# A change to a kernel

A Trainium2 kernel in raw Bass. Each change is traced through the code before it is run; then its result is given, and at the end why.

## The inputs

From the reference program:

~~~python
kernel_name = 'mk_prb_d2_jaxref_r4_6b225a'
~~~

The reference program's inputs, by name, type and shape:

~~~text
L0_attn_x: float32 [2, 2048, 256]
L0_attn_c_attn_w: float32 [256, 768]
L0_attn_c_attn_b: float32 [768]
L0_attn_c_proj_w: float32 [256, 256]
L0_attn_c_proj_b: float32 [256]
L0_ffn_ln_g: float32 [256]
L0_ffn_ln_b: float32 [256]
L0_ffn_abel_w: float32 [256, 256]
L0_ffn_abel_b: float32 [256]
L0_ffn_gate_w_moe: float32 [256, 8]
L0_ffn_gate_b_moe: float32 [8]
L0_ffn_w1: float32 [8, 256, 1024]
L0_ffn_b1: float32 [8, 1024]
L0_ffn_w2: float32 [8, 1024, 256]
L0_ffn_b2: float32 [8, 256]
L0_ffn_gens: float32 [3, 256, 256]
L0_ffn_mix_w: float32 [512, 1]
L0_ffn_mix_b: float32 [1]
L1_attn_in_proj_w: float32 [1024, 256]
L1_attn_conv_w: float32 [512, 1, 4]
L1_attn_conv_b: float32 [512]
L1_attn_x_proj_w: float32 [48, 512]
L1_attn_dt_proj_w: float32 [512, 16]
L1_attn_dt_proj_b: float32 [512]
L1_attn_A_log: float32 [512, 16]
L1_attn_D: float32 [512]
L1_attn_out_proj_w: float32 [256, 512]
L1_ffn_weight: float32 [256, 256]
L1_ffn_alpha: float32 [1]
L1_ffn_bias: float32 [256]
~~~

## The kernel

This version passes the check below. Parts that the changes do not touch are left out, as marked.

~~~python
from contextlib import ExitStack
import concourse.bass as bass
from concourse import mybir
F32 = mybir.dt.float32
BF16 = mybir.dt.bfloat16
I32 = mybir.dt.int32
ALU = mybir.AluOpType
ACT = mybir.ActivationFunctionType
AX = mybir.AxisListType
ds = bass.ds
P = 128
B, S, D = 2, 2048, 256
T = B * S
NT = T // P
KD = D // P
H, HS = 16, 16
SCALE = float(HS) ** -0.5
E, DF = 8, 4 * D
# ... lines 19 to 21 left out
CH = 512
TPC = CH // P
NC = T // CH
CPB = S // CH
QT = S // P
HG = 4
# ... lines 28 to 33 stand in the diff
FULL = ROWS + 3
MASKED = -1e30
TAYLOR = 10
INNER = 2 * D
KI = INNER // P
NS = 16
# ... lines 40 to 43 left out
NBLK = TOPK * NT + E
BIG = [P, TPC, D]
NQ = NS // 4
class Chain:
    def __init__(self, eng, sem):
        self.eng, self.sem, self.base, self.turn, self.n = eng, sem, 0, 0, 0
    def enter(self, turn):
        self.base, self.n, self.turn = self.base + self.n, 0, turn
    def leave(self, turns, per):
        assert self.n == per, (self.n, per)
        self.base, self.turn, self.n = self.base + turns * per, 0, 0
    def mark(self, ins):
        ins.then_inc(self.sem, 1)
        self.n += 1
        return self.base + self.turn + self.n
    def link(self, ins):
        self.eng.wait_ge(self.sem, self.mark(ins))
    def straight(self):
        self.base, self.n = self.base + self.n, 0
# ... lines 63 to 122 left out
def build(nc, x, aw, ab, pw, pb, ln_g, ln_b, abel_w, abel_b, gate_w, gate_b, w1, b1, w2, b2, gens, gens_t,
          mix_w, mix_b, in_wt, conv_t, conv_b, xp_wt, dt_wt, dt_b, a_log, dd, out_wt, tern_wt, alpha, tern_b, out):
    with ExitStack() as ctx:
        ctx.enter_context(nc.allow_non_contiguous_dma(reason="vectors of a few hundred elements"))
        def sb(name, shape, dt=F32, at=ctx):
            return at.enter_context(nc.sbuf_tensor(name, shape, dt))
        def sem(name):
            return ctx.enter_context(nc.semaphore(name))
        def dram(name, shape, dt=F32):
            return nc.dram_tensor(name, shape, dt, kind="Internal").ap()
        def row(t):
            return t.rearrange("(a n) -> a n", a=1)
        def cols(t):
            return t.rearrange("(k p) -> p k", p=P)
        def rows(t):
            return t.rearrange("(t p) d -> p t d", p=P)
        def fat(t):
            return t.rearrange("(k p) n -> p k n", p=P)
        qk_d = dram("qk_parts", [3, 2, NG * GR, S], BF16)
        v_d = dram("v_rows", [T, D])
        xn_d = dram("xn_rows", [T, D])
# ... lines 144 to 151 left out
        ps = ctx.enter_context(nc.psum_tensor("ps", [P, 8, 512], F32))
        idf = sb("idf", [P, P])
        ones_r = sb("ones_r", [1, P])
# ... lines 155 to 172 left out
        wd = sb("wd", [P, NT, E], at=m0)
# ... lines 174 to 179 left out
        B2 = sb("B2", [E, D], at=m0)
        bpj = sb("bpj", [1, D], at=m0)
        wpj = sb("wpj", [P, KD, D], at=m0)
        m1 = ExitStack()
        X = sb("X", [P, NT, D], at=m1)
        XN = sb("XN", [P, NT, D], at=m1)
# ... lines 186 to 188 left out
        gt = sb("gt", [P, NROT, KD, D], at=m1)
        gb = sb("gb", [P, NROT, KD, D], at=m1)
        er = sb("er", [P, NROT, KD, D], at=m1)
        et = sb("et", [P, NROT, KD, D], at=m1)
        kid = sb("kid", [P, TAYLOR, KD, D], BF16, at=m1)
        nrm = sb("nrm", [P, 8], at=m1)
# ... lines 195 to 206 stand in the diff
        qf = sb("qf", [P, 2, CH], at=m1)
        qr = sb("qr", [P, CH], at=m1)
        q3 = sb("q3", [P, 4, 3, CH], BF16, at=m1)
        Vc = sb("Vc", [P, TPC, D], at=m1)
        ABc = sb("ABc", [P, TPC, D], at=m1)
        lgt = sb("lgt", [P, NT, E], at=m1)
        top = sb("top", [P, 6, NT, E], at=m1)
        tri = sb("tri", [P, P], at=m1)
        onet = sb("onet", [P, NT], at=m1)
        run = sb("run", [P, E, NT], at=m1)
        blk = sb("blk", [P, NBLK], at=m1)
        blki = sb("blki", [P, NBLK], I32, at=m1)
        ex = sb("ex", [P, 6, E], at=m1)
        exi = sb("exi", [P, 2, E], I32, at=m1)
# ... lines 221 to 224 left out
        W1 = sb("W1", [P, E, KD, DF], at=mw)
# ... lines 226 to 242 left out
        W2 = sb("W2", [P, E, KF, D], at=m4)
# ... lines 244 to 263 left out
        wdc = sb("wdc", [P, TPC, E], at=m3)
        wtc = sb("wtc", [P, TOPK, TPC], at=m3)
        wdT = sb("wdT", [E, CH], at=m3)
# ... lines 267 to 299 left out
        Ch = sb("Ch", [P, 6, 2, CH])
        xo = sb("xo", [P, TPC, D])
        s_phase = sem("s_phase")
        s_alone = sem("s_alone")
        c_dve, c_act, c_pool, s_const = sem("c_dve"), sem("c_act"), sem("c_pool"), sem("s_const")
        s_x, s_w, s_g = sem("s_x"), sem("s_w"), sem("s_g")
# ... lines 306 to 317 stand in the diff
        s_vl, s_vg = sem("s_vl"), sem("s_vg")
        s_full, s_free = sem("s_full"), sem("s_free")
        s_score, s_exp, s_pv = sem("s_score"), sem("s_exp"), sem("s_pv")
        s_md = sem("s_md")
        s_oT, s_aod = sem("s_oT"), sem("s_aod")
        s_mn, s_mr, s_mrow = sem("s_mn"), sem("s_mr"), [sem(f"s_mrow{i}") for i in range(CPB)]
# ... lines 324 to 344 left out
        def alone(eng):
            eng.sem_inc(s_alone, 1)
        x_t = x.rearrange("b (t p) d -> p (b t) d", p=P)
        out_t = out.rearrange("b (t p) d -> p (b t) d", p=P)
        @block.sync
        def _(sp):
            n = NT // 4
            for c in range(4):
# ... lines 353 to 359 stand in the diff
            sp.sem_inc(s_vd, 16)
            sp.sem_inc(s_ad, 16)
# ... lines 362 to 382 stand in the diff
                    sp.wait_ge(s_q3, n * 4 + (m + 1 + 1))
                    dst = qk_d[:, m // 2, :, :].rearrange("a r t -> r a t")[
                        ds(b * (2 * P) + (m % 2) * P, P), :, ds(c * CH, CH)]
                    sp.dma_start(dst, q3[:, m, :, :]).then_inc(s_qd, 16)
                sp.wait_ge(s_vc, n + 2)
# ... lines 388 to 394 stand in the diff
            sp.wait_ge(s_x2d, 16 * (NC + 1))
            sp.wait_ge(s_zd, 16 * (NBLK // 8))
            stage_end(sp, 2)
            def load_stack(g, par, w, part):
                half = slice(part * (S // 2), (part + 1) * (S // 2))
                for c in range(len(QPART)):
                    src = qk_d[(QPART, KPART)[w][c], w, ds(g * GR, GR), half].rearrange("(h d) t -> d h t", h=HG)
                    sp.dma_start((qs, ks)[w][c * HS:(c + 1) * HS, par, :, half], src).then_inc(s_qk[par][part], 16)
# ... lines 403 to 409 left out
            def batch_rows(t, g):
                return t.rearrange("(b t p) n -> b p t n", p=P, b=B)[g // GPB, :, :, ds((g % GPB) * GR, GR)]
# ... lines 412 to 419 left out
            def load_rows(c):
                sp.wait_ge(s_sent, c + 1)
                sp.dma_start(x2g[:, :, :], rows(x2_d)[:, ds(c * TPC, TPC), :]).then_inc(s_x2g, 16)
            def period(g, par, plan, base, more, stack):
                load_rows(g)
                if more:
# ... lines 426 to 442 left out
            sp.dma_start(tw[:, :, :], fat(tern_wt)).then_inc(s_tw, 16)
            sp.dma_start(alph[:, :], row(alpha).broadcast_to([P, 1])).then_inc(s_tw, 16)
            sp.dma_start(tb[:, :], row(tern_b)).then_inc(s_tw, 16)
            sp.dma_start(wpj[:, :, :], fat(pw)).then_inc(s_cw, 16)
            sp.dma_start(bpj[:, :], row(pb)).then_inc(s_cw, 16)
            sp.dma_start(B2[:, :], b2).then_inc(s_cw, 16)
            sp.dma_start(mixw[:, :, :], mix_w.rearrange("(a k n) c -> a k (n c)", a=1, k=2).broadcast_to([P, 2, D])).then_inc(s_cw, 16)
            sp.dma_start(mixb[:, :], row(mix_b).broadcast_to([P, 1])).then_inc(s_cw, 16)
            for dst, src in ((inw[:, :, :], fat(in_wt)), (cb[:, :], cols(conv_b)), (xpw[:, :, :], fat(xp_wt)), (dtw[2 * NS:, :], dt_wt),
                             (dtb[:, :], cols(dt_b)), (A[:, :, :], a_log.rearrange("(k p) n -> p k n", p=P)),
                             (Dv[:, :], cols(dd)), (outw[:, :, :], fat(out_wt))):
                sp.dma_start(dst, src).then_inc(s_lw, 16)
            for e in range(E):
# ... lines 456 to 458 left out
            with sp.Fori(0, NG // 2 - 1) as i:
# ... lines 460 to 467 left out
            for a in range(3):
                sp.dma_start(bt[32 * a:32 * a + E, :], b1).then_inc(s_b, 16)
            def load_block(i, par):
                sp.dma_start(xg[:, par, :], xs_d[ds(i * P, P), :]).then_inc(s_xg[par], 16)
            def store_block(i, par):
                sp.wait_ge(s_yb, i + 2)
                sp.dma_start(ys_d[ds(i * P, P), :], yb[:, par, :]).then_inc(s_ys[par], 16)
            sp.sem_inc(s_ys[0], 16)
            sp.sem_inc(s_ys[1], 16)
            load_block(0, 0)
            load_block(1, 1)
            for e in range(E):
                sp.dma_start(W2[:, e, :, :], w2[e, :, :].rearrange("(k p) f -> p k f", p=P)).then_inc(s_ew2, 16)
            with sp.Fori(0, NBLK // 2 - 1) as i:
# ... lines 482 to 490 left out
            def load_chunk(c, par):
                for k, src in enumerate((x_t, rows(xn_d), rows(ab_d), rows(at_d))):
                    sp.dma_start(inx[:, par, k, :, :], src[:, ds(c * TPC, TPC), :]).then_inc(s_ci[par], 16)
            def store_columns(c):
                sp.wait_ge(s_x1T, c + 1)
                sp.dma_start(x1T_d[:, :, ds(c * CH, CH)], x1T[:, :, :]).then_inc(s_x1d, 16)
            def store_rows(c):
                sp.wait_ge(s_res, c + 3)
                sp.dma_start(rows(x1_d)[:, ds(c * TPC, TPC), :], x1o[:, :, :]).then_inc(s_co, 16)
            load_chunk(0, 0)
            load_chunk(1, 1)
            sp.sem_inc(s_co, 16)
            sp.sem_inc(s_x1d, 16)
# ... lines 504 to 506 left out
            with sp.Fori(0, NC // 2 - 2) as i:
# ... lines 508 to 528 left out
            def finish(n):
                sp.dma_start(xo[:, :, :], rows(x1_d)[:, n * TPC:(n + 1) * TPC, :]).then_inc(s_xo, 16)
# ... lines 531 to 535 left out
            sp.dma_start(cwr[:, :, :], conv_t.rearrange("(a j) n -> a j n", a=1).broadcast_to([P, TAPS, INNER])).then_inc(s_cwr, 16)
            for n in range(2, NC):
                sp.wait_ge(s_jfull, JOB["z3", n - 2] + 1)
                load_columns(n)
                if n > 2:
                    finish(n - 3)
            for n in range(NC - 3, NC):
                finish(n)
            stage_end(sp, 6)
# ... lines 545 to 550 stand in the diff
            po.mark(pool.memset(mask_q[:, :], 0.0))
            po.mark(pool.memset(mask_k[:, :], 0.0))
            po.mark(pool.memset(kid[:, :, :, :], 0.0))
            pool.memset(ones_r[:, :], 1.0).then_inc(s_const, 1)
            pool.memset(ones_s[:, :], 1.0).then_inc(s_const, 1)
            po.settle()
            for m in (idf, idb):
                pool.affine_select(out=m[:, :], in_=m[:, :], compare_op=ALU.not_equal, fill=1.0, base=0,
                                   pattern=[[-1, P]], channel_multiplier=1).then_inc(s_const, 1)
            pool.affine_select(out=mask_q[:, :], in_=mask_q[:, :], compare_op=ALU.is_ge, fill=MASKED, base=0,
                               pattern=[[-1, P]], channel_multiplier=1).then_inc(s_const, 1)
            pool.affine_select(out=mask_k[:, :], in_=mask_k[:, :], compare_op=ALU.is_ge, fill=MASKED, base=0,
                               pattern=[[1, P]], channel_multiplier=-1).then_inc(s_const, 1)
            for k in range(TAYLOR):
                pool.affine_select(out=kid[:, k, :, :], in_=kid[:, k, :, :], compare_op=ALU.not_equal,
                                   fill=float(k + 1), base=0, pattern=[[P, KD], [-1, D]],
                                   channel_multiplier=1).then_inc(s_const, 1)
            stage_end(pool, 1)
            po.mark(pool.memset(onet[:, :], 1.0))
            po.link(pool.memset(tri[:, :], 1.0))
            po.mark(pool.affine_select(out=tri[:, :], in_=tri[:, :], compare_op=ALU.is_gt, fill=0.0, base=0,
                                       pattern=[[1, P]], channel_multiplier=-1))
            po.link(pool.iota(blki[:, :], pattern=[[1, NBLK]], base=0, channel_multiplier=0))
            pool.sem_inc(s_pos, 1)
# ... lines 575 to 579 left out
            def spread(g, par):
                pool.wait_ge(s_vl, (g + 1) * 16)
                alone(pool)
                pool.tensor_copy(vg[:, par, :, :, 0:HS], vl[:, :, :].rearrange("p t (h d) -> p t h d", h=HG)).then_inc(s_vg, 1)
            def scatter(c):
                pool.wait_ge(s_x2g, c * 16 + 16)
                alone(pool)
                po.link(pool.tensor_copy(sidx[:, :, :], slot[:, ds(c * TPC, TPC), :]))
                alone(pool)
# ... lines 589 to 593 left out
                pool.sem_inc(s_sent, 1)
            spread(0, 0)
            with pool.Fori(0, NG // 2 - 1) as i:
                po.enter(i * 2)
# ... lines 598 to 602 left out
                po.leave(NG // 2 - 1, 2)
# ... lines 604 to 610 left out
            for e in range(E):
# ... lines 612 to 614 left out
            pool.sem_inc(s_bz, 1)
            stage_end(pool, 4)
            def gather(c, par):
                alone(pool)
                po.link(pool.tensor_copy(gidx[:, par, :, :], slot[:, ds(c * TPC, TPC), :]))
                alone(pool)
# ... lines 621 to 631 left out
            with pool.Fori(0, NC // 2 - 1) as i:
                po.enter(i * 4)
# ... lines 634 to 637 left out
                po.leave(NC // 2 - 1, 4)
            base_sum(NC - 2, 0)
            base_sum(NC - 1, 1)
            po.straight()
            stage_end(pool, 5)
            po.mark(pool.memset(pick8[:, :, :], 0.0))
            po.mark(pool.memset(pickBC[:, :, :], 0.0))
            po.mark(pool.memset(fold[:, :, :], 1.0))
# ... lines 646 to 656 left out
            pool.sem_inc(s_pick8, 1)
            def series(m, step):
                p = dtx[:, m % 2, :, :]
                if step == 0:
# ... lines 661 to 663 left out
                    po.mark(pool.tensor_scalar(p, te[:, :, :], 1.0 / 3, -0.5, ALU.mult, ALU.add))
                if step == 1:
                    po.settle()
                    po.mark(pool.tensor_tensor(p, p, te[:, :, :], ALU.mult))
                if step == 2:
                    po.settle()
                    po.mark(pool.tensor_scalar(p, p, 1.0, None, ALU.add))
# ... lines 671 to 675 left out
            for k in range(NC * UNITS):
# ... lines 677 to 685 left out
                pool.tensor_tensor(Ch[:, k % 6, :, :], hh[:, k % 3, :, :], Cb[:, par:par + 1, :].broadcast_to([P, 2, CH]),
# ... lines 687 to 694 left out
        def _(act):
# ... lines 696 to 703 left out
            act.activation(gb[:, :, :, :], gt[:, :, :, :], ACT.Copy, scale=nrm[:, 1:2]).then_inc(s_scaled, 1)
            act.activation(er[:, :, :, :], ga[:, :, :, :], ACT.Copy, scale=nrm[:, 1:2]).then_inc(s_scaled, 1)
            for k in range(TAYLOR, 0, -1):
                for g in range(NROT):
                    act.wait_ge(s_hor, (TAYLOR - k) * NROT + g + 1)
                    act.activation(er[:, g, :, :], ps[:, g, :].rearrange("p (k n) -> p k n", k=KD), ACT.Copy,
                                   scale=1.0 / k).then_inc(s_hev, 1)
                if k == TAYLOR // 2:
                    deviation(0)
            for g in range(NROT):
                act.wait_ge(s_hor, TAYLOR * NROT + g + 1)
                act.activation(et[:, g, :, :], ps[:, 3 + g, :].rearrange("p (k n) -> p k n", k=KD), ACT.Copy).then_inc(s_hev, 1)
            squarings = act.value_load(nri[0:1, 2:3], min_val=1, max_val=200)
            with act.Fori(0, squarings) as i:
                for g in range(NROT):
                    act.wait_ge(s_sqp, i * NROT + (g + 1))
                    act.activation(er[:, g, :, :], ps[:, g, :].rearrange("p (k n) -> p k n", k=KD), ACT.Copy).then_inc(s_sqe, 1)
                    act.activation(et[:, g, :, :], ps[:, 3 + g, :].rearrange("p (k n) -> p k n", k=KD), ACT.Copy).then_inc(s_sqe, 1)
            deviation(1)
            act.wait_ge(s_fin, 1)
            act.activation(gb[:, 0, :, :], ps[:, 6, :].rearrange("p (k n) -> p k n", k=KD), ACT.Copy).then_inc(s_fev, 1)
# ... lines 725 to 748 stand in the diff
            act.sem_inc(s_exp, NE)
            act.sem_inc(s_oT, 1)
            def evict(g, qc, base, plan):
                act.wait_ge(s_pv, g * STEPS + (LAST_STEP[qc] + 1 + 2))
                before = [r for r, u in enumerate(ring_of(plan)) if u == ("back", qc - 1)]
                act.wait_ge(s_full, base + (before[0] + 1 if before else 0))
                act.activation(oT[:, :], ps[:, 7, :], ACT.Copy).then_inc(s_oT, 1)
            def exps(g, base, plan):
                for n, (h, qc, kt, q0) in enumerate(EU):
# ... lines 758 to 761 left out
                    if n % HG == HG - 1 and n // HG - 1 in LAST_STEP:
                        evict(g, EU[n - HG][1], base, plan)
                evict(g, CPB - 1, base, plan)
            with act.Fori(0, NG - 1) as g:
# ... lines 766 to 768 left out
            act.sem_inc(s_xgT, 1)
            act.sem_inc(s_gelu, 2)
# ... lines 771 to 777 left out
            def gelu(i, par):
                act.wait_ge(s_hid, i + 3)
                act.wait_ge(s_turn, i + 1)
                act.activation(hg[:, par, :], ps[:, 2 * par:2 * par + 2, :].rearrange("p a n -> p (a n)"), ACT.Gelu).then_inc(s_gelu, 1)
# ... lines 782 to 784 left out
            with act.Fori(0, NBLK // 2 - 1) as i:
# ... lines 786 to 795 left out
            def front_columns(c):
                act.wait_ge(s_ctp, c + 1)
                act.activation(atT[:, :, :], ps[:, 0:2, :], ACT.Copy).then_inc(s_cT, 1)
                act.activation(wdT[:, :], ps[0:E, 2, :], ACT.Copy).then_inc(s_cT, 1)
            def moe_columns(c):
                act.wait_ge(s_cmp, c + 1)
                act.activation(moT[:, :, :], ps[:, 0:2, :], ACT.Copy).then_inc(s_cmT, 1)
            def combine(c, more):
                act.wait_ge(s_cz, c + 1)
                act.activation(gate[:, 3, :], gate[:, 2, :], ACT.Sigmoid, bias=mixb[:, 0:1]).then_inc(s_cg, 1)
                if more:
# ... lines 807 to 809 left out
                if more:
# ... lines 811 to 813 left out
                act.activation(x1T[:, :, :], ps[:, 0:2, :], ACT.Copy).then_inc(s_x1T, 1)
            front_columns(0)
            moe_columns(0)
            with act.Fori(0, NC - 1) as c:
# ... lines 818 to 830 left out
            def take_xp(m):
                act.wait_ge(s_jfull, JOB["xp", m] + 1)
                act.activation(xps[:, :], ps[0:NX, 7, :], ACT.Copy).then_inc(s_jfree, 1)
# ... lines 834 to 847 left out
            def take_BC(m, w):
# ... lines 849 to 851 left out
                act.activation((Bb, Cb)[w][:, m % 2, :], ps[:, 7, :], ACT.Copy).then_inc(s_jfree, 1)
            def take_z(m, d):
                act.wait_ge(s_jfull, JOB[f"z{d}", m] + 1)
                act.activation(zs[:, m % 2, d, :], ps[:, 7, :], ACT.Copy).then_inc(s_jfree, 1)
# ... lines 856 to 900 left out
        def _(dve):
# ... lines 902 to 908 left out
            def statistics(k):
                v = [sm[:, 6 * k + j, :] for j in range(6)]
                dv.link(dve.tensor_tensor(v[0], st[:, :, 1], st[:, :, 4], ALU.add))
                dv.link(dve.tensor_tensor(v[1], st[:, :, 1], st[:, :, 4], ALU.subtract))
# ... lines 913 to 920 left out
            with dve.Fori(0, NT) as i:
                dv.enter(i)
                dv.mark(dve.bn_stats(st[:, ds(i, 1), :], X[:, ds(i, 1), :]))
                dv.leave(NT, 1)
            dv.settle()
            statistics(0)
            with dve.Fori(0, NT) as i:
                dv.enter(i * 2)
                dv.link(dve.tensor_scalar(XN[:, ds(i, 1), :], X[:, ds(i, 1), :], sm[:, 4, ds(i, 1)], sm[:, 5, ds(i, 1)],
                                          ALU.mult, ALU.add))
                dv.mark(dve.bn_stats(st[:, ds(i, 1), :], XN[:, ds(i, 1), :]))
                dv.leave(NT, 2)
            dv.settle()
            statistics(1)
            dve.sem_inc(s_q3, 1)
# ... lines 936 to 952 stand in the diff
                dve.wait_ge(s_qd, n * 64 + 64)
                for m in range(4):
                    dve.wait_ge(s_qf, n * 4 + (m + 3))
                    dv.link(dve.tensor_copy(q3[:, m, 0, :], qf[:, m % 2, :]))
                    dv.link(dve.tensor_tensor(qr[:, :], qf[:, m % 2, :], q3[:, m, 0, :], ALU.subtract))
# ... lines 958 to 969 stand in the diff
            dv.link(dve.memset(rank, 0.0))
            for e in range(E):
                big = lgt[:, :, e:e + 1]
                dv.mark(dve.tensor_tensor(tmp[:, :, 0:e + 1], big.broadcast_to([P, NT, e + 1]), lgt[:, :, 0:e + 1], ALU.is_gt))
                if e + 1 < E:
                    dv.mark(dve.tensor_tensor(tmp[:, :, e + 1:E], big.broadcast_to([P, NT, E - e - 1]), lgt[:, :, e + 1:E], ALU.is_ge))
                dv.settle()
                dv.link(dve.tensor_tensor(rank, rank, tmp, ALU.add))
            dv.mark(dve.tensor_scalar(s0, rank, 0.0, None, ALU.is_equal))
            dv.mark(dve.tensor_scalar(s1, rank, 1.0, None, ALU.is_equal))
            dv.settle()
            dv.link(dve.tensor_tensor(tmp, s1, s0, ALU.subtract))
            dv.link(dve.tensor_tensor(tmp, tmp, lgt[:, :, :], ALU.mult))
# ... lines 983 to 987 left out
            def per_token(v):
                return v.rearrange("p (t a) -> p t a", a=1).broadcast_to([P, NT, E])
# ... lines 990 to 992 left out
            before = ps[:, 6, 0:NT * E].rearrange("p (t e) -> p t e", e=E)
            total = ps[:, 7, 0:NT * E].rearrange("p (t e) -> p t e", e=E)
            dve.wait_ge(s_pos, 1)
            for e in range(E):
                dv.mark(dve.tensor_tensor_scan(run[:, e, :], onet[:, :], total[:, :, e], 0.0, ALU.mult, ALU.add))
# ... lines 998 to 1001 left out
            dv.link(dve.tensor_tensor_scan(ex[:, 1, :], onet[:, 0:E], ex[:, 0, :], 0.0, ALU.mult, ALU.add))
            dv.link(dve.tensor_tensor(ex[:, 2, :], ex[:, 1, :], ex[:, 0, :], ALU.subtract))
            dv.link(dve.tensor_scalar(ex[:, 3, :], ex[:, 2, :], float(P), None, ALU.mult))
            dv.link(dve.tensor_tensor(place, before, run[:, :, :].rearrange("p e t -> p t e"), ALU.add))
            dv.link(dve.tensor_tensor(place, place, total, ALU.subtract))
            dv.link(dve.tensor_tensor(place, place, ex[:, 3:4, :].broadcast_to([P, NT, E]), ALU.add))
# ... lines 1008 to 1012 left out
            dv.mark(dve.tensor_copy(blk[:, :], blki[:, :]))
            dv.link(dve.memset(eid[:, :], 0.0))
            for e in range(E):
                dv.link(dve.scalar_tensor_tensor(out=eid[:, :], in0=blk[:, :], scalar=ex[:, 1, e:e + 1], in1=eid[:, :],
                                                 op0=ALU.is_ge, op1=ALU.add))
            dv.link(dve.tensor_scalar(eid[:, :], eid[:, :], float(E - 1), None, ALU.min))
# ... lines 1019 to 1023 left out
            def ring(gm, gx, base, plan):
                for r, u in enumerate(ring_of(plan)):
# ... lines 1026 to 1037 left out
                    elif u[0] == "turn":
# ... lines 1039 to 1043 left out
                        dve.tensor_tensor(nr[:, :], v, n3[:, qc, 0, :], ALU.subtract).then_inc(s_free, 1)
                        dve.wait_ge(s_free, base + (r + 1))
                        dv.link(dve.tensor_copy(n3[:, qc, 1, :], nr[:, :]))
                        dve.tensor_tensor(n3[:, qc, 2, :], nr[:, :], n3[:, qc, 1, :], ALU.subtract).then_inc(s_mr, 1)
                        dve.wait_ge(s_mr, gm * CPB + (qc + 1))
                    else:
# ... lines 1050 to 1054 left out
                        r4 = rec[:, :, :].rearrange("p t (h a) -> p t h a", a=1).broadcast_to([P, TPC, HG, HS])
# ... lines 1056 to 1064 left out
            dve.sem_inc(s_hT, 1)
            dve.sem_inc(s_yb, 1)
# ... lines 1067 to 1075 left out
            dve.tensor_copy(pickb[:, :, :], pick[:, :].rearrange("p (i a) -> p i a", a=1).broadcast_to([P, NBLK, P])).then_inc(s_pick, 1)
# ... lines 1077 to 1094 left out
            dve.sem_inc(s_cx, 1)
            dve.sem_inc(s_res, 2)
# ... lines 1097 to 1106 left out
            def expert_weights(c):
                if not (isinstance(c, int) and c == 0):
                    dve.wait_ge(s_ctp, c)
                dve.tensor_copy(wdc[:, :, :], wd[:, ds(c * TPC, TPC), :]).then_inc(s_cwd, 1)
            def moe(c, par):
# ... lines 1112 to 1119 left out
                for t in range(TPC):
                    ins = dve.scalar_tensor_tensor(out=mot[:, t, :], in0=yg[:, par, t, 1, :], scalar=wtc[:, 1, t:t + 1],
# ... lines 1122 to 1132 left out
            def combine(c, par, more, first=False):
# ... lines 1134 to 1164 left out
                for t in range(TPC):
                    dve.tensor_scalar(x1n[:, t, :], x1c[:, t, :], x1v[:, t, 0:1], x1r[:, 2, t:t + 1],
                                      ALU.subtract, ALU.mult).then_inc(s_x1n, 1)
# ... lines 1168 to 1173 left out
            with dve.Fori(0, NC // 2 - 2) as i:
# ... lines 1175 to 1177 left out
                dv.leave(NC // 2 - 2, 42)
# ... lines 1179 to 1182 left out
            dv.straight()
# ... lines 1184 to 1186 left out
            for j in range(TAPS):
                dv.mark(dve.tensor_tensor(Wc[:, j, :, :], inw[:, :, 0:INNER], cwr[:, j:j + 1, :].broadcast_to([P, KD, INNER]), ALU.mult))
            dv.settle()
            dve.sem_inc(s_wts, 1)
            dve.wait_ge(s_expA, 1)
            dve.wait_ge(s_pick8, 1)
            for d in range(KI):
                dv.mark(dve.tensor_scalar(Dd[:, d, :], idf[:, :], Dv[:, d:d + 1], None, ALU.mult))
            dv.link(dve.tensor_scalar(A[:, :, :], A[:, :, :], -1.0, MASKED, ALU.mult, ALU.max))
            for d in range(KI):
                dv.mark(dve.tensor_tensor(WA[:, 4 * d:4 * d + 4, :].rearrange("p i (g n) -> p (i g) n", n=NS),
                                          pick8[:, :, :].rearrange("p i (g n) -> p (i g) n", n=NS),
                                          A[:, d:d + 1, :].broadcast_to([P, 32, NS]), ALU.mult))
            dv.settle()
            dve.sem_inc(s_wts, 1)
# ... lines 1202 to 1211 left out
            def drive(k):
# ... lines 1213 to 1218 left out
                dve.tensor_tensor(Bu[:, k % 3, :, :], ps[:, 4:6, :], Bb[:, par:par + 1, :].broadcast_to([P, 2, CH]), ALU.mult).then_inc(s_Bu, 1)
# ... lines 1220 to 1257 left out
            add(NC - 1, 0)
            add(NC - 1, 1)
            stage_end(dve, 6)
        @block.tensor
        def _(pe):
            def mm(o, lhsT, rhs, start=True, stop=True, **kw):
# ... lines 1264 to 1270 stand in the diff
                    last = mm(half(6 + g // 2, g % 2), ones_s[:, :], gb[:, min(g, NROT - 1), k, :], k == 0, k == KD - 1)
            last.then_inc(s_nrm_ps, 1)
            pe.wait_ge(s_scaled, 2)
            for k in range(TAYLOR, 0, -1):
                for g in range(NROT):
                    if k < TAYLOR:
                        pe.wait_ge(s_hev, (TAYLOR - 1 - k) * NROT + g + 1)
                    for m in range(KD):
                        mm(half(g, m), idb[:, :], kid[:, k - 1, m, :], True, False)
                        if k == TAYLOR:
                            last = mm(half(g, m), idf[:, :], er[:, g, m, :], False, True)
                        else:
                            for j in range(KD):
                                last = mm(half(g, m), gb[:, g, j, m * P:(m + 1) * P], er[:, g, j, :], False, j == KD - 1)
                    last.then_inc(s_hor, 1)
            for g in range(NROT):
                pe.wait_ge(s_hev, (TAYLOR - 1) * NROT + g + 1)
                for m in range(KD):
                    for j in range(KD):
                        last = pe.transpose(ps[:, 3 + g, m * D + j * P:m * D + (j + 1) * P], er[:, g, j, m * P:(m + 1) * P], idf[:, :])
                last.then_inc(s_hor, 1)
            pe.wait_ge(s_hev, (TAYLOR + 1) * NROT)
            squarings = pe.value_load(nri[0:1, 2:3], min_val=1, max_val=200)
            pe.sem_inc(s_sqe, 2 * NROT)
            with pe.Fori(0, squarings) as i:
                for g in range(NROT):
                    pe.wait_ge(s_sqe, i * (2 * NROT) + 2 * (g + 1))
                    for m in range(KD):
                        for j in range(KD):
                            mm(half(g, m), et[:, g, j, m * P:(m + 1) * P], er[:, g, j, :], j == 0, j == KD - 1)
                    for m in range(KD):
                        for j in range(KD):
                            last = mm(half(3 + g, m), er[:, g, j, m * P:(m + 1) * P], et[:, g, j, :], j == 0, j == KD - 1)
                    last.then_inc(s_sqp, 1)
            pe.wait_ge(s_sqe, squarings * (2 * NROT) + 2 * NROT)
            for m in range(KD):
                for j in range(KD):
                    last = mm(half(6, m), er[:, 1, j, m * P:(m + 1) * P], et[:, 0, j, :], j == 0, j == KD - 1)
            last.then_inc(s_fin, 1)
            pe.wait_ge(s_fev, 1)
            for m in range(KD):
                for j in range(KD):
# ... lines 1313 to 1357 stand in the diff
            mm(ps[:, 6, 0:NT * E], tri[:, :], both)
            mm(ps[:, 7, 0:NT * E], ones_s[:, :], both).then_inc(s_cnt, 1)
            stage_end(pe, 2)
            pe.sem_inc(s_pv, 2)
            def attention(g, gm, base, plan, par, loads):
                r = 0
                for u in plan:
# ... lines 1365 to 1392 left out
                    bank = 2 * (r % 2)
                    if not (isinstance(base, int) and base + r < 2):
                        pe.wait_ge(s_free, base + (r - 1))
                    if u[0] == "max":
# ... lines 1397 to 1399 left out
                        for j in range(0, n, 512):
                            w = min(512, n - j)
                            diagonal = k0 + j + w == P * (t + 1)
                            last = mm(ps[:, bank + j // 512, 0:w], qs[0:ROWS, 1 - par, h, t * P:(t + 1) * P],
                                      ks[0:ROWS, 1 - par, h, k0 + j:k0 + j + w], True, not diagonal)
                            if diagonal:
                                last = mm(ps[:, bank + j // 512, w - P:w], idb[:, :], mask_q[:, :], False, True)
                    elif u[0] == "turn":
                        pe.wait_ge(s_mn, gm * CPB + (u[1] + 1))
                        last = pe.transpose(ps[0:HG * TPC, bank, 0:P], mn[:, u[1], :], idf[:, :])
                    else:
                        pe.wait_ge(s_oT, g * CPB + (u[1] + 2))
                        for t in range(TPC):
                            last = pe.transpose(ps[:, bank, t * P:(t + 1) * P], oT[:, t * P:(t + 1) * P], idf[:, :])
# ... lines 1414 to 1417 left out
            with pe.Fori(0, NG // 2 - 1) as i:
# ... lines 1419 to 1424 left out
            pe.sem_inc(s_hid, 2)
            pe.sem_inc(s_turn, 2)
            pe.sem_inc(s_dn, 2)
            pe.wait_ge(s_ew, E * 16)
            pe.wait_ge(s_pick, 1)
            def expert_of(i):
                return pe.value_load(eidi[0:1, ds(i, 1)], min_val=0, max_val=E - 1)
            def rows_in(i, par):
                pe.wait_ge(s_xg[par], i // 2 * 16 + 16)
                pe.wait_ge(s_xgT, i + 1)
                for k in range(KD):
                    last = pe.transpose(ps[:, 6, k * P:(k + 1) * P], xg[:, par, k * P:(k + 1) * P], idf[:, :])
                last.then_inc(s_tp, 1)
            def hidden(i, par):
# ... lines 1439 to 1441 left out
                for j in range(2):
                    o = ps[:, 2 * par + j, :]
                    mm(o, pickb[:, ds(i, 1), :].rearrange("p a n -> p (a n)"), b3[:, j * 512:(j + 1) * 512], True, False)
# ... lines 1445 to 1464 left out
            pe.wait_ge(s_ew2, E * 16)
# ... lines 1466 to 1688 left out
~~~

## The check

Each version is built for the chip and then run in the instruction-level simulator with its race detector on. The run must end, and the outputs must be finite and agree with the reference within bounds. A version can fail by a data race, a semaphore race, a deadlock, NaN or inf, wrong values, a read of memory that it has not written, or a refusal by the build. The simulator fills memory that was never written with NaN and refuses most reads of bytes that still belong to an earlier tile. The race detector takes semaphore waits and drains, with what follows from them, as order. Queue order serves between TensorE's matmuls and transposes, except in the row-tile case below; on another engine it does not order a compute instruction's write after an earlier compute instruction's read, whatever the distance. It also counts as data races, when nothing orders them, two engines on one PSUM bank and 32-partition quadrant, reads included; two matmuls from different row tiles of one tiling mode into one bank and quadrant; and two Pool instructions in which different Q7 cores both read or both write the same 16 partitions, the cores being counted from each operand's start partition. A wait on an engine's compute instruction covers its earlier compute instructions. Most reads of SBUF or PSUM bytes last written under another tensor's name are refused, padding included.

## Change 1, to the kernel above

~~~diff
--- before.py
+++ after.py
@@ -28,6 +28,7 @@
 NG = B * H // HG
 GPB = NG // B
 GR = HG * HS
+AG = D + E
 QPART = (0, 0, 1, 0, 2, 1)
 KPART = (0, 1, 0, 2, 0, 1)
 ROWS = len(QPART) * HS
@@ -195,12 +196,11 @@
         nri = sb("nri", [P, 8], I32, at=m1)
         wqkv = sb("wqkv", [P, KD, 3 * D], at=m1)
         bqk = sb("bqk", [P, 4], at=m1)
-        bv = sb("bv", [1, D], at=m1)
-        wab = sb("wab", [P, KD, D], at=m1)
-        bab = sb("bab", [1, D], at=m1)
-        wg = sb("wg", [P, KD, E], at=m1)
-        bg = sb("bg", [1, E], at=m1)
-        XNc = sb("XNc", [P, TPC, D], at=m1)
+        bvb = sb("bvb", [P, 1, D], at=m1)
+        wag = sb("wag", [P, KD, AG], at=m1)
+        bag = sb("bag", [96, 2, AG], at=m1)
+        bag3 = sb("bag3", [96, AG], BF16, at=m1)
+        ones_b = sb("ones_b", [96, P], BF16, at=m1)
         x2h = sb("x2h", [P, TPC, D], at=m1)
         xTc = sb("xTc", [P, KD, CH], at=m1)
         x2c = sb("x2c", [P, KD, CH], at=m1)
@@ -306,12 +306,13 @@
         s_nrm_abs, s_nrm_ps, s_sc, s_scaled = sem("s_nrm_abs"), sem("s_nrm_ps"), sem("s_sc"), sem("s_scaled")
         s_hor, s_hev, s_sqp, s_sqe, s_fin, s_fev = (sem(n) for n in ("s_hor", "s_hev", "s_sqp", "s_sqe", "s_fin", "s_fev"))
         s_var, s_std, s_xn = sem("s_var"), sem("s_std"), sem("s_xn")
-        s_xnc, s_x2h = sem("s_xnc"), sem("s_x2h")
+        s_x2h = sem("s_x2h")
+        s_bagz, s_bagd, s_bag = sem("s_bagz"), sem("s_bagd"), sem("s_bag")
         s_tx, s_xT, s_t2, s_x2c = sem("s_tx"), sem("s_xT"), sem("s_t2"), sem("s_x2c")
         s_qp, s_qf, s_q3, s_qd = sem("s_qp"), sem("s_qf"), sem("s_q3"), sem("s_qd")
         s_vp, s_vc, s_vd = sem("s_vp"), sem("s_vc"), sem("s_vd")
         s_ap, s_ac, s_ad = sem("s_ap"), sem("s_ac"), sem("s_ad")
-        s_lp, s_lc, s_nd, s_x2t = sem("s_lp"), sem("s_lc"), sem("s_nd"), sem("s_x2t")
+        s_lc, s_nd = sem("s_lc"), sem("s_nd")
         s_top, s_tex = sem("s_top"), sem("s_tex")
         s_stack = sem("s_stack")
         s_qk = [[sem(f"s_qk{i}{j}") for j in range(2)] for i in range(2)]
@@ -353,7 +354,6 @@
                 sp.dma_start(X[:, c * n:(c + 1) * n, :], x_t[:, c * n:(c + 1) * n, :]).then_inc(s_x, 16)
             sp.dma_start(ga[:, :, :, :], gens.rearrange("g (k p) n -> p g k n", p=P)).then_inc(s_g, 16)
             sp.dma_start(gt[:, :, :, :], gens_t.rearrange("g (k p) n -> p g k n", p=P)).then_inc(s_g, 16)
-            sp.sem_inc(s_nd, 16)
             sp.sem_inc(s_x2d, 16)
             sp.sem_inc(s_sent, 1)
             sp.sem_inc(s_qd, 64)
@@ -362,21 +362,22 @@
             sp.sem_inc(s_aod, 16)
             sp.dma_start(wqkv[:, :, :], fat(aw)).then_inc(s_w, 16)
             sp.dma_start(bqk[:, :], cols(ab[0:2 * D])).then_inc(s_w, 16)
-            sp.dma_start(bv[:, :], row(ab[2 * D:3 * D])).then_inc(s_w, 16)
-            sp.dma_start(wab[:, :, :], fat(abel_w)).then_inc(s_w, 16)
-            sp.dma_start(bab[:, :], row(abel_b)).then_inc(s_w, 16)
-            sp.dma_start(wg[:, :, :], fat(gate_w)).then_inc(s_w, 16)
-            sp.dma_start(bg[:, :], row(gate_b)).then_inc(s_w, 16)
+            sp.dma_start(bvb[:, 0, :], row(ab[2 * D:3 * D]).broadcast_to([P, D])).then_inc(s_w, 16)
+            sp.dma_start(wag[:, :, 0:D], fat(abel_w)).then_inc(s_w, 16)
+            sp.dma_start(wag[:, :, D:AG], fat(gate_w)).then_inc(s_w, 16)
             sp.dma_start(lng[:, 0, :], cols(ln_g)).then_inc(s_w, 16)
             sp.dma_start(lng[:, 1, :], cols(ln_b)).then_inc(s_w, 16)
+            sp.wait_ge(s_bagz, 1)
+            for a in range(3):
+                sp.dma_start(bag[32 * a:32 * a + 1, 0, 0:D], row(abel_b)).then_inc(s_bagd, 16)
+                sp.dma_start(bag[32 * a:32 * a + 1, 0, D:AG], row(gate_b)).then_inc(s_bagd, 16)
             sp.wait_ge(s_zero, 1)
             for c in range(NBLK // 8):
                 sp.dma_start(rows(xs_d)[:, c * 8:(c + 1) * 8, :], zero[:, :].rearrange("p (t n) -> p t n", n=D)).then_inc(s_zd, 16)
             stage_end(sp, 1)
+            sp.dma_start(rows(xn_d), XN[:, :, :]).then_inc(s_nd, 16)
             with sp.Fori(0, NC) as n:
                 b, c = n // CPB, n % CPB
-                sp.wait_ge(s_xnc, n + 1)
-                sp.dma_start(rows(xn_d)[:, ds(n * TPC, TPC), :], XNc[:, :, :]).then_inc(s_nd, 16)
                 sp.wait_ge(s_x2h, n * TPC + TPC)
                 sp.dma_start(rows(x2_d)[:, ds(n * TPC, TPC), :], x2h[:, :, :]).then_inc(s_x2d, 16)
                 for m in range(4):
@@ -388,7 +389,7 @@
                 sp.dma_start(rows(v_d)[:, ds(n * TPC, TPC), :], Vc[:, :, :]).then_inc(s_vd, 16)
                 sp.wait_ge(s_ac, n + 2)
                 sp.dma_start(rows(ab_d)[:, ds(n * TPC, TPC), :], ABc[:, :, :]).then_inc(s_ad, 16)
-            sp.wait_ge(s_nd, 16 * (NC + 1))
+            sp.wait_ge(s_nd, 16)
             sp.wait_ge(s_qd, 64 * (NC + 1))
             sp.wait_ge(s_vd, 16 * (NC + 1))
             sp.wait_ge(s_ad, 16 * (NC + 1))
@@ -545,6 +546,8 @@
         @block.gpsimd
         def _(pool):
             po = Chain(pool, c_pool)
+            pool.memset(bag[:, 0, :], 0.0).then_inc(s_bagz, 1)
+            pool.memset(ones_b[:, :], 1.0).then_inc(s_const, 1)
             pool.memset(zero[:, :], 0.0).then_inc(s_zero, 1)
             po.mark(pool.memset(idf[:, :], 0.0))
             po.mark(pool.memset(idb[:, :], 0.0))
@@ -725,24 +728,20 @@
             act.wait_ge(s_fin, 2)
             act.activation(rot[:, :, :], ps[:, 7, :].rearrange("p (k n) -> p k n", k=KD), ACT.Copy).then_inc(s_fev, 1)
             stage_end(act, 1)
-            act.wait_ge(s_w, 9 * 16)
+            act.wait_ge(s_w, 7 * 16)
             act.sem_inc(s_ac, 1)
             act.sem_inc(s_qf, 2)
             with act.Fori(0, NC) as n:
                 act.wait_ge(s_tx, n + 1)
-                act.wait_ge(s_nd, n * 16 + 16)
-                alone(act)
-                act.activation(XNc[:, :, :], XN[:, ds(n * TPC, TPC), :], ACT.Copy).then_inc(s_xnc, 1)
-                act.wait_ge(s_tx, n + 2)
                 act.wait_ge(s_vp, n + 1)
                 act.activation(xTc[:, :, :], ps[:, 0:2, :], ACT.Copy).then_inc(s_xT, 1)
                 for m in range(4):
                     act.wait_ge(s_qp, n * 4 + (m + 1))
                     act.wait_ge(s_q3, n * 4 + (m if m > 1 else 1))
                     act.activation(qf[:, m % 2, :], ps[:, 4 + m % 2, :], ACT.Identity, bias=bqk[:, m:m + 1]).then_inc(s_qf, 1)
-                act.wait_ge(s_ap, n + 1)
+                act.wait_ge(s_ap, n + 2)
                 act.wait_ge(s_ad, n * 16 + 16)
-                act.activation(ABc[:, :, :], ps[:, 0:2, :].rearrange("p k (t n) -> p (k t) n", n=D), ACT.Gelu).then_inc(s_ac, 1)
+                act.activation(ABc[:, :, :], ps[:, 0:4, 0:D], ACT.Gelu).then_inc(s_ac, 1)
             act.wait_ge(s_top, 1)
             act.activation(sm[:, 2, :], sm[:, 1, :], ACT.Exp).then_inc(s_tex, 1)
             stage_end(act, 2)
@@ -936,17 +935,24 @@
             dve.sem_inc(s_vc, 1)
             dve.sem_inc(s_lc, 1)
             stage_end(dve, 1)
-            dve.wait_ge(s_w, 9 * 16)
-            with dve.Fori(0, NC) as n:
-                dv.enter(n * 12)
+            dve.wait_ge(s_w, 7 * 16)
+            dve.wait_ge(s_bagd, 6 * 16)
+            dv.link(dve.tensor_copy(bag3[:, :], bag[:, 0, :]))
+            dv.link(dve.tensor_tensor(bag[:, 1, :], bag[:, 0, :], bag3[:, :], ALU.subtract))
+            dv.mark(dve.tensor_copy(bag3[32:64, :], bag[32:64, 1, :]))
+            dv.link(dve.tensor_copy(bag3[64:96, :], bag[64:96, 1, :]))
+            dv.link(dve.tensor_tensor(bag[64:96, 1, :], bag[64:96, 1, :], bag3[64:96, :], ALU.subtract))
+            dve.tensor_copy(bag3[64:96, :], bag[64:96, 1, :]).then_inc(s_bag, 1)
+            def second_norm(n):
                 dve.wait_ge(s_t2, n + 1)
                 dve.wait_ge(s_x2d, n * 16 + 16)
                 for t in range(TPC):
                     i = n * TPC + t
                     dve.tensor_scalar(x2h[:, t, :], XN[:, ds(i, 1), :], sm[:, 10, ds(i, 1)], sm[:, 11, ds(i, 1)],
                                       ALU.mult, ALU.add).then_inc(s_x2h, 1)
+            def evict(n, more):
                 dve.wait_ge(s_t2, n + 2)
-                dve.wait_ge(s_lp, n + 1)
+                dve.wait_ge(s_ap, n + 1)
                 for k in range(KD):
                     dve.tensor_scalar(x2c[:, k, :], ps[:, 2 + k, :], lng[:, 0, k:k + 1], lng[:, 1, k:k + 1],
                                       ALU.mult, ALU.add).then_inc(s_x2c, 1)
@@ -958,12 +964,21 @@
                     dv.link(dve.tensor_copy(q3[:, m, 1, :], qr[:, :]))
                     dve.tensor_tensor(q3[:, m, 2, :], qr[:, :], q3[:, m, 1, :], ALU.subtract).then_inc(s_q3, 1)
                     dve.wait_ge(s_q3, n * 4 + (m + 2))
+                if more:
+                    second_norm(n + 1)
+                dve.wait_ge(s_ac, n + 2)
+                dve.tensor_copy(lgt[:, ds(n * TPC, TPC), :], ps[:, 0:4, D:AG]).then_inc(s_lc, 1)
                 dve.wait_ge(s_vp, n + 2)
                 dve.wait_ge(s_vd, n * 16 + 16)
-                dve.tensor_copy(Vc[:, :, :], ps[:, 6:8, :].rearrange("p k (t n) -> p (k t) n", n=D)).then_inc(s_vc, 1)
-                dve.wait_ge(s_lp, n + 2)
-                dve.tensor_copy(lgt[:, ds(n * TPC, TPC), :], ps[:, 2, 0:TPC * E].rearrange("p (t e) -> p t e", e=E)).then_inc(s_lc, 1)
-                dv.leave(NC, 12)
+                dve.tensor_tensor(Vc[:, :, :], ps[:, 6:8, :].rearrange("p k (t n) -> p (k t) n", n=D),
+                                  bvb[:, :, :].broadcast_to(BIG), ALU.add).then_inc(s_vc, 1)
+            second_norm(0)
+            dv.straight()
+            with dve.Fori(0, NC - 1) as n:
+                dv.enter(n * 12)
+                evict(n, True)
+                dv.leave(NC - 1, 12)
+            evict(NC - 1, False)
             dve.wait_ge(s_lc, NC + 1)
             dv.settle()
             rank, tmp, s0, s1 = (top[:, k, :, :] for k in range(4))
@@ -1264,7 +1279,7 @@
                 return pe.matmul(o, lhsT, rhs, start=start, stop=stop, **kw)
             def half(bank, m):
                 return ps[:, bank, m * D:(m + 1) * D]
-            pe.wait_ge(s_const, 6 + TAYLOR)
+            pe.wait_ge(s_const, 7 + TAYLOR)
             pe.wait_ge(s_nrm_abs, 1)
             for g in range(NROT + 1):
                 for k in range(KD):
@@ -1313,45 +1328,43 @@
                     last = mm(half(7, m), gb[:, 0, j, m * P:(m + 1) * P], er[:, 2, j, :], j == 0, j == KD - 1)
             last.then_inc(s_fin, 1)
             stage_end(pe, 1)
-            pe.sem_inc(s_tx, 1)
             pe.sem_inc(s_t2, 1)
             pe.sem_inc(s_vp, 1)
-            pe.sem_inc(s_lp, 1)
-            pe.wait_ge(s_w, 9 * 16)
-            with pe.Fori(0, NC) as n:
-                for src, bank, got, done, free in ((XNc, 0, (s_xnc, n + 1), s_tx, s_ac), (x2h, 2, (s_x2h, n * 4 + 4), s_t2, s_lc)):
-                    pe.wait_ge(*got)
-                    pe.wait_ge(free, n + 1)
-                    for t in range(TPC):
-                        for k in range(KD):
-                            last = pe.transpose(ps[:, bank + k, t * P:(t + 1) * P], src[:, t, k * P:(k + 1) * P], idf[:, :])
-                    last.then_inc(done, 1)
+            pe.sem_inc(s_ap, 1)
+            pe.wait_ge(s_w, 7 * 16)
+            for n in range(NC):
+                if n:
+                    pe.wait_ge(s_ac, n + 1)
+                    pe.wait_ge(s_lc, n + 1)
+                for t in range(TPC):
+                    for k in range(KD):
+                        last = pe.transpose(ps[:, k, t * P:(t + 1) * P], XN[:, n * TPC + t, k * P:(k + 1) * P], idf[:, :])
+                last.then_inc(s_tx, 1)
+                pe.wait_ge(s_x2h, n * 4 + 4)
+                for t in range(TPC):
+                    for k in range(KD):
+                        last = pe.transpose(ps[:, 2 + k, t * P:(t + 1) * P], x2h[:, t, k * P:(k + 1) * P], idf[:, :])
+                last.then_inc(s_t2, 1)
                 pe.wait_ge(s_xT, n + 1)
                 for m in range(4):
                     pe.wait_ge(s_qf, n * 4 + (m + 1))
                     for k in range(KD):
                         last = mm(ps[:, 4 + m % 2, :], wqkv[:, k, m * P:(m + 1) * P], xTc[:, k, :], k == 0, k == KD - 1)
                     last.then_inc(s_qp, 1)
+                pe.wait_ge(s_x2c, n * KD + KD)
+                pe.wait_ge(s_bag, 1)
+                for t in range(TPC):
+                    o = ps[:, t, 0:AG]
+                    for k in range(KD):
+                        mm(o, x2c[:, k, t * P:(t + 1) * P], wag[:, k, :], k == 0, False)
+                    last = mm(o, ones_b[0:65, :], bag3[0:65, :], False, True)
+                last.then_inc(s_ap, 1)
                 pe.wait_ge(s_vc, n + 1)
                 for t in range(TPC):
                     o = half(6 + t // 2, t % 2)
                     for k in range(KD):
-                        mm(o, xTc[:, k, t * P:(t + 1) * P], wqkv[:, k, 2 * D:3 * D], k == 0, False)
-                    last = mm(o, ones_r[:, :], bv[:, :], False, True)
+                        last = mm(o, xTc[:, k, t * P:(t + 1) * P], wqkv[:, k, 2 * D:3 * D], k == 0, k == KD - 1)
                 last.then_inc(s_vp, 1)
-                pe.wait_ge(s_x2c, n * KD + KD)
-                for t in range(TPC):
-                    o = half(t // 2, t % 2)
-                    for k in range(KD):
-                        mm(o, x2c[:, k, t * P:(t + 1) * P], wab[:, k, :], k == 0, False)
-                    last = mm(o, ones_r[:, :], bab[:, :], False, True)
-                last.then_inc(s_ap, 1)
-                for t in range(TPC):
-                    o = ps[:, 2, t * E:(t + 1) * E]
-                    for k in range(KD):
-                        mm(o, x2c[:, k, t * P:(t + 1) * P], wg[:, k, :], k == 0, False)
-                    last = mm(o, ones_r[:, :], bg[:, :], False, True)
-                last.then_inc(s_lp, 1)
             pe.wait_ge(s_cnt, 1)
             pe.wait_ge(s_pos, 1)
             both = top[:, 4, :, :].rearrange("p t e -> p (t e)")
~~~

### Trace

1. Hunks, in order.
 - `AG = D + E` = 264.
 - SBUF in `m1`: out go `bv`, `wab`, `bab`, `wg`, `bg`, `XNc`; in come `bvb`, `wag`, `bag`, `bag3`, `ones_b`.
 - Semaphores: `s_xnc`, `s_lp`, `s_x2t` out; `s_bagz`, `s_bagd`, `s_bag` in.
 - sync: seed of `s_nd` dropped, weight DMAs regrouped, six bias DMAs into `bag`, one store of all of `XN`, wait `s_nd` 16.
 - gpsimd: memsets of `bag[:, 0, :]` and `ones_b`.
 - scalar: `XNc` copy removed, Gelu now reads banks 0 to 3, columns 0:256.
 - vector: `bag3` split, `second_norm`/`evict` with a peeled last trip, logits from columns 256:264, value bias added here.
 - tensor: `s_const` 7 + TAYLOR, loop unrolled, fused matmul of 264 columns.

2. Space per partition. Removed: 1024 + 2048 + 1024 + 64 + 32 + 4096 = 8288 bytes. Added: 1024 + 2112 + 2112 + 528 + 256 = 6032. The stage shrinks.

3. Does `s_w` reach 7 * 16? The DMAs are `wqkv`, `bqk`, `bvb`, `wag[:, :, 0:D]`, `wag[:, :, D:AG]` and two `lng`: seven, 112. The three printed waiters on 112 agree. `s_const`: `ones_b`, `ones_r`, `ones_s`, `idf`, `idb`, `mask_q`, `mask_k` are 7, plus 10 kid selects, 17 = `7 + TAYLOR`. Any waiter in left-out lines is not visible.

4. Who writes `bag` and `bag3`? `pool.memset(bag[:, 0, :], 0.0)` raises `s_bagz`; sync waits for it before the six row DMAs, and vector waits for all 6 * 16 of `s_bagd`. The full count means all landed, as the Trainium skill's DMA page states. `bag[:, 1, :]` is never memset; its first access is the write of `bag[:, 0, :] - bag3` over all 96 partitions, so no unwritten read arises.

5. Is the three-way split right and ordered? With bias v on rows 0, 32, 64: `bag3` = hi on all; plane 1 = v - hi. The marked copy puts bf16(v - hi) in rows 32:64, the linked one in 64:96. The link waits on a later count and covers the marked copy. Then plane 1 of 64:96 becomes the second residue, linked, and the last copy puts it in row 64 with `s_bag`. Each overwrite of something read follows a link. `ones_b[0:65]` against `bag3[0:65]` sums hi + mid + lo; the other rows are zero, residues included. Operand starts are 0, 32, 64, and the two SBUF inputs of each subtract start in one quadrant. The value is the bias to nearly fp32.

6. The chain counter. The split gives 5 marks; `second_norm(0)` gives none; `dv.straight()` folds them in. Inside `evict` each of four m has three links, 12, which meets `dv.leave(NC - 1, 12)`. NC = 8, so the loop runs n = 0 to 6; base grows by 84, and `evict(7, False)` adds 12 with turn 0. No count is off.

7. Can the new XN store race? `rows(xn_d), XN` is issued after `stage_end(sp, 1)`. `XN` was written by vector in stage 1, settled, and in stage 2 the printed lines only read it. The body of `stage_end` is left out; XN's former scalar reader relied on that same boundary. `s_nd` now has one increment, 16, matching the wait of 16. The token layout p t d is that of the removed chunk copy.

8. PSUM banks 0 and 1, n = 0. Tensor transposes XN without waiting; stage 1 has ended. Scalar waits `s_tx` 1, which is now met only by the transposes because the seed is gone, and `s_vp` 1 (seed), then reads banks 0:2 and raises `s_xT` to 1. Tensor waits `s_xT` 1 and `s_x2c` 2 before the fused matmuls overwrite banks 0 to 3; `s_x2c` 2 means vector has read both banks 2 and 3. Could scalar and vector then meet on a bank? Gelu waits `s_ap` 2 (seed 1 plus the fused group); vector's logits copy waits `s_ac` 2 (seed 1 plus Gelu). They are serial, so the shared bank closes there.

9. Trip n = 3. Tensor starts with `s_ac` 4 and `s_lc` 4: Gelu 2 and logits copy 2 are finished, so all four banks are free. `s_x2h` 16 needs `second_norm(3)`, issued inside `evict(2)`. That needs `s_t2` 4 (transposes of chunk 2 done with `x2h`) and `s_x2d` 64 (seed plus stores 0, 1, 2). Sync issues store 2 at the head of its trip 2, before anything that waits on `evict(2)`'s tail. `x2c` is rewritten after `s_ap` 4, the end of the fused matmuls of chunk 2; `xTc` after `s_vp` 4, the value matmuls of chunk 2, which now come last on the queue and cover its earlier readers.

10. Is there a cycle through the reordered waits? Fused matmuls n follow the four qk groups; group m needs `s_qf` 4n + m + 1, that is the eviction of m - 2. Scalar's m = 2 needs `s_q3` 4n + 2, from vector's m = 0, which needs `s_qf` 4n + 3 and the previous `s_qd`. All lie earlier than `s_ac` in each engine's order. Gelu n needs only store n - 1 of `ABc`. Vector's `Vc` waits `s_vp` n + 2, and value matmuls need only `s_vc` n + 1. Sync waits `s_vc`, then `s_ac`; both get raised. No loop.

11. Last trip, n = 7. `second_norm(7)` ran at n = 6; `evict(7, False)` skips the next. Totals: `s_x2h` 32, `s_lc` 9 = NC + 1, `s_vc` 9, `s_x2d` stores reach 16 * 9. The later waits agree.

12. Legality and accumulation. A group is two fp32 matmuls then a bf16 one into columns 0:264 of one bank, M = 128 throughout, `start` only on the first. The PSUM page of the Trainium skill has flagless matmuls add where bits are set, which the first set on all 264 columns. fp32 and bf16 already share a group in the Taylor loop, and 264 columns fit the 512 of a bank. Value groups in banks 6 and 7 finish one before the next clears bits. `Vc` takes one PSUM input and `bvb` broadcast from [P, 1, D], one SBUF input.

13. The removed scalar copy carried `alone(act)`. The printed `alone` only raises `s_alone`, and no printed line waits on it.

14. Weighing. No fault was followed to an end. The riskiest new access is the logits read of `ps[:, 0:4, D:AG]` beside Gelu on the same four banks; `dve.wait_ge(s_ac, n + 2)` closes it, and tensor's `s_ac` and `s_lc` waits close the reuse. What remains is unseen waiters in left-out lines. A pass is expected.

Verdict before the run: it passes the check (chance of passing: 90 in 100).

### Result

The version passed the check. It also gave the right result on a Trainium2 chip.

## Why change 1 passed

A near version failed with a data race:

~~~text
PsumBankConflict: PSUM bank conflict (core 0): Activation READ(ps) and the earlier PE WRITE(ps) both use PSUM bank 0, partitions 0-31, and nothing orders them: the earlier instruction is PE instruction #301 and engine Activation is only synchronized with PE instructions through #298.
Prior Instruction I-9545 :  PE Matmult out=[dt.float32@ps_set:[[4096, 128], [1, 264]]] in=[dt.bfloat16@bag3_set:[[264, 65], [1, 264]], dt.bfloat16@ones_b_set:[[128, 65], [1, 128]]] start_tensor_calc=False stop_tensor_calc=True tile_size=(128, 128) tile_position=(0, 0) 
[cut]
~~~

From that version to this one:

~~~diff
--- before.py
+++ after.py
@@ -740,5 +740,5 @@
                     act.wait_ge(s_q3, n * 4 + (m if m > 1 else 1))
                     act.activation(qf[:, m % 2, :], ps[:, 4 + m % 2, :], ACT.Identity, bias=bqk[:, m:m + 1]).then_inc(s_qf, 1)
-                act.wait_ge(s_ap, n + 1)
+                act.wait_ge(s_ap, n + 2)
                 act.wait_ge(s_ad, n * 16 + 16)
                 act.activation(ABc[:, :, :], ps[:, 0:4, 0:D], ACT.Gelu).then_inc(s_ac, 1)
@@ -967,5 +967,5 @@
                 if more:
                     second_norm(n + 1)
-                dve.wait_ge(s_ap, n + 2)
+                dve.wait_ge(s_ac, n + 2)
                 dve.tensor_copy(lgt[:, ds(n * TPC, TPC), :], ps[:, 0:4, D:AG]).then_inc(s_lc, 1)
                 dve.wait_ge(s_vp, n + 2)
~~~

The riskiest place is banks 0 to 3. The fused matmuls write `ps[:, t, 0:AG]`; scalar then reads columns 0:256 and vector columns 256:264 of the same four banks.

The change adds `pe.sem_inc(s_ap, 1)`, a seed, so `n + 1` now means the previous chunk and `act.wait_ge(s_ap, n + 2)` means chunk n's group has finished. In the kernel before the change `s_ap` had no seed, so `n + 1` was right there.

The near version kept `n + 1`. Its message names the Gelu's engine reading bank 0 against PE #301, the `bag3`/`ones_b` matmul. Activation was ordered only through #298. That fits the wait on `s_qp` for the last qk group: the three matmuls of t = 0 follow it, ending at #301. The chunk is not named.

The second line, `dve.wait_ge(s_ac, n + 2)`, puts the logits copy after Gelu n. With `s_ap` there, both engines could read one bank and quadrant together; that pair alone was not run. The deciding rule, stated by the check and the Trainium skill's PSUM page, is that two engines on one bank and quadrant need order, reads included. Tensor's `s_ac` and `s_lc` waits protect the reuse.

The trace in hindsight. The forecast was right. Step 8 decided it: it counts the seed in `s_ap` 2, and finds Gelu and the logits copy serial through `s_ac` 2. Step 9 closes the reuse of the banks with `s_ac` 4 and `s_lc` 4, and both counts hold on recount.

Step 10 is false in "Gelu n needs only store n - 1 of `ABc`": it also waits for `s_ap` n + 2, the fused group of chunk n. No cycle follows, since that group needs nothing of Gelu n. The same step's "value matmuls need only `s_vc` n + 1" names just the last wait before them: on the queue they also follow the waits on `s_xT`, `s_x2c` and `s_bag`, none of which needs those matmuls.

Steps 3, 7 and 13 rested in part on left-out lines: other waiters on the constants, the body of `stage_end`, and `s_alone`. The pass shows that none of these fails the check; the chip run gave the right result as well.

To carry over. When a change adds or drops a semaphore's seed increment, recount every wait on that semaphore. Where two engines come to read different columns of one PSUM bank, look for a wait that orders them with each other as well as with the writer.
